# A change to a kernel

A Trainium2 kernel in Tile. Each change is traced through the code before it is run; then its result is given, and at the end why.

## The inputs

From the reference program:

~~~python
kernel_name = 'mk_cond_seq_d4_seqx_r2_1ec00c'
~~~

The reference program's inputs, by name, type and shape:

~~~text
x: float32 [8, 512, 512]
condB_dt: float32 [8]
itok_B_34_63: int32 [8]
fside_Bx16xSxS_0: float32 [8, 16, 512, 512]
itok_B_0_7: int32 [8]
condB_safetyscore: float32 [8]
mask_Bx1xSxS_bk0: bool [8, 1, 512, 512]
L0_cond_A_grid: float32 [2, 512, 512]
L0_cond_B_grid: float32 [3, 512, 512]
L1_cond_W_ada: float32 [512, 1024]
L1_cond_b_ada: float32 [1024]
L1_cond_Wq: float32 [512, 512]
L1_cond_bq: float32 [512]
L1_cond_Wk: float32 [512, 512]
L1_cond_bk: float32 [512]
L1_cond_Wv: float32 [512, 512]
L1_cond_bv: float32 [512]
L1_cond_Wo: float32 [512, 512]
L1_cond_bo: float32 [512]
L1_cond_W1: float32 [512, 2048]
L1_cond_b1: float32 [2048]
L1_cond_W2: float32 [2048, 512]
L1_cond_b2: float32 [512]
L1_cond_g2: float32 [512]
L1_cond_beta2: float32 [512]
L2_cond_Wi: float32 [8, 512, 2048]
L2_cond_bi: float32 [8, 2048]
L2_cond_Wo: float32 [8, 2048, 512]
L2_cond_bo: float32 [8, 512]
L2_cond_gamma: float32 [8, 512]
L2_cond_beta: float32 [8, 512]
L3_cond_U: float32 [512, 32]
L3_cond_V: float32 [512, 32]
L3_cond_safety_bias: float32 [512]
L3_cond_gate_w1: float32 [128, 512]
L3_cond_gate_b1: float32 [128]
L3_cond_gate_w2: float32 [1, 128]
L3_cond_gate_b2: float32 [1]
L3_cond_resp_w: float32 [512, 32]
L3_cond_resp_b: float32 [512]
~~~

## The kernel

This version passes the check below. Parts that the changes do not touch are left out, as marked.

~~~python
import math
from contextlib import ExitStack
import numpy as np
import concourse.bass as bass
import concourse.tile as tile
from concourse import mybir
from concourse.masks import make_identity
from concourse._compat import with_exitstack
F32 = mybir.dt.float32
BF16 = mybir.dt.bfloat16
I32 = mybir.dt.int32
U8 = mybir.dt.uint8
# ... lines 13 to 15 left out
PSUM = bass.MemoryType.PSUM
NB = 8
S = 512
D = 512
P = 128
R = 4
NH = 16
HD = 32
FF = 2048
NJ = FF // P
KC = D // P
RK = 32
NEG = -1.0e30
QSCALE = 1.0 / math.sqrt(HD)
LN_EPS = 1e-5
LN_EPS2 = 1e-12
GS_EPS = 1e-8
@with_exitstack
def fused_kernel(ctx: ExitStack, tc: tile.TileContext, a: dict):
    nc = tc.nc
    const = ctx.enter_context(tc.tile_pool(name="const", bufs=1))
    small = ctx.enter_context(tc.tile_pool(name="small", bufs=4))
    xp = ctx.enter_context(tc.tile_pool(name="xp", bufs=1))
    ident = const.tile([P, P], F32, name="ident")
    make_identity(nc, ident)
    mhalf = const.tile([P, R], F32, name="mhalf")
    nc.gpsimd.memset(mhalf, -0.5)
    phalf = const.tile([P, 1], F32, name="phalf")
    nc.gpsimd.memset(phalf, 0.5)
    sc1 = const.tile([P, KC, NB], F32, name="sc1")
    shift = const.tile([P, KC, NB], F32, name="shift")
    eidx = const.tile([1, NB], I32, name="eidx")
    nc.sync.dma_start(eidx, a["eidx"][None, :])
    sigs = const.tile([P, NB], F32, name="sigs")
    nc.sync.dma_start(sigs, a["safety"][None, :].to_broadcast([P, NB]))
    nc.scalar.activation(sigs, sigs, AF.Sigmoid)
    xt = [xp.tile([P, R, D], F32, name=f"x{b}", tag=f"x{b}") for b in range(NB)]
    def rstd_of(var, eps, n, tag):
        v = small.tile([P, n], F32, name=f"{tag}_v", tag=f"{tag}_v")
        nc.vector.tensor_scalar(v, var, eps, None, ALU.add)
        r = small.tile([P, n], F32, name=f"{tag}_r", tag=f"{tag}_r")
# ... lines 57 to 71 stand in the diff
        nc.sync.dma_start(wada, a["W_ada"].rearrange("(k p) m -> p k m", p=P))
        ti = ep.tile([P, NB], I32, name="ti")
        nc.scalar.dma_start(ti, a["tok"][None, :].to_broadcast([P, NB]))
        freq = ep.tile([P, 2], F32, name="freq")
        nc.scalar.dma_start(freq, a["c_freq"])
        bada = ep.tile([P, 2 * KC], F32, name="bada")
        nc.scalar.dma_start(bada, a["b_ada"])
        tf = ep.tile([P, NB], F32, name="tf")
        nc.vector.tensor_copy(tf, ti)
        nc.vector.tensor_scalar(tf, tf, 40.0, None, ALU.mult)
        ang = ep.tile([P, 2, NB], F32, name="ang")
        for c in range(2):
            nc.vector.tensor_scalar(ang[:, c, :], tf, freq[:, c : c + 1], None, ALU.mult)
        kk = ep.tile([P, 2, NB], F32, name="kk")
        magic = 12582912.0
        nc.vector.tensor_scalar(kk, ang, 1.0 / (2.0 * math.pi), magic, ALU.mult, ALU.add)
        nc.vector.tensor_scalar(kk, kk, magic, None, ALU.subtract)
# ... lines 89 to 95 left out
        sc = ep.tile([P, KC, NB], F32, name="sc")
        nc.scalar.activation(sc[:, 0:2, :], ang, AF.Sin)
        neg = ep.tile([P, 2, NB], F32, name="neg")
# ... lines 99 to 103 left out
        pe = eps_.tile([P, 2 * KC, NB], F32, name="pe")
        for m in range(2 * KC):
            for k in range(KC):
                nc.tensor.matmul(
                    pe[:, m, :], lhsT=wada[:, k, m * P : (m + 1) * P], rhs=sc[:, k, :],
                    start=(k == 0), stop=(k == KC - 1),
                )
        for m in range(KC):
# ... lines 112 to 121 stand in the diff
        cp = ctx.enter_context(tc.tile_pool(name="coef", bufs=1))
        ihalf = cp.tile([P, P], F32, name="ihalf")
        nc.gpsimd.tensor_scalar_mul(ihalf, ident, 0.5)
        inhalf = cp.tile([P, P], F32, name="inhalf")
        nc.gpsimd.tensor_scalar_mul(inhalf, ident, -0.5)
# ... lines 127 to 133 left out
        nc.scalar.dma_start(gw, a["c_ghost"].to_broadcast([P, 16]))
        dth = cp.tile([P, NB], F32, name="dth")
        nc.scalar.dma_start(dth, a["dt"][None, :].to_broadcast([P, NB]))
        nc.vector.tensor_scalar(dth, dth, 0.5, None, ALU.mult)
        xe = cp.tile([2 * NB, D], F32, name="xe")
        def load_halo(t, src):
            nc.sync.dma_start(t[:, 1 : R + 1, :], src.rearrange("(p r) j -> p r j", r=R))
            nc.gpsimd.dma_start(
                t[1:P, 0, :], src[0 : S - R, :].rearrange("(p r) j -> p r j", r=R)[:, R - 1, :]
            )
            nc.gpsimd.dma_start(
                t[0 : P - 1, R + 1, :], src[R:S, :].rearrange("(p r) j -> p r j", r=R)[:, 0, :]
            )
            nc.scalar.dma_start(t[0:1, 0, :], src[0:1, :])
            nc.scalar.dma_start(t[P - 1 : P, R + 1, :], src[S - 1 : S, :])
        def ghost_q(q, rows, tag):
            n = q.shape[0]
            d = small.tile([n, rows, 2], F32, name=f"{tag}_d", tag=f"{tag}_d")
            nc.vector.tensor_tensor(d, q[:, :, 1:513:511], q[:, :, 2:512:509], ALU.subtract)
# ... lines 153 to 155 left out
        def ghost_ab(ga, gb, rows, tag):
            n = ga.shape[0]
            t = small.tile([n, 2, rows, 8], F32, name=f"{tag}_g", tag=f"{tag}_g")
            for i, (u, v) in enumerate(
                ((ga[:, :, 1:5], gb[:, :, 0:4]), (gb[:, :, 508:512], ga[:, :, 509:513]))
            ):
                for k, w in enumerate((u, v)):
                    o = 8 * i + 4 * k
                    nc.vector.tensor_tensor(
                        t[:, i, :, 4 * k : 4 * k + 4],
                        w,
                        gw[:n, None, o : o + 4].to_broadcast([n, rows, 4]),
# ... lines 168 to 171 left out
        with tc.tile_pool(name="raw", bufs=1) as rp:
# ... lines 173 to 175 left out
            b1 = rp.tile([P, R, D], F32, name="b1")
# ... lines 177 to 187 left out
        with tc.tile_pool(name="edge", bufs=1) as gp:
# ... lines 189 to 208 left out
            pp = gp.tile([n, 3, D], F32, name="pp")
# ... lines 210 to 225 left out
            nc.vector.tensor_tensor(s1, ec[:, 11, :], ec[:, 10, :], ALU.subtract)
# ... lines 227 to 230 left out
            nc.vector.tensor_tensor(acc, acc, ga[:, 0, 1:513], ALU.subtract)
            nc.vector.tensor_tensor(acc, acc, gb[:, 0, 0:512], ALU.subtract)
            nc.vector.scalar_tensor_tensor(xe, acc, dte, fe[:, 0, :], ALU.mult, ALU.add)
            nc.vector.tensor_scalar(xe, xe, 0.0, None, ALU.max)
        wp = ctx.enter_context(tc.tile_pool(name="l0", bufs=1))
        ps = ctx.enter_context(tc.tile_pool(name="l0_ps", bufs=2, space=PSUM))
        for b in range(NB):
            f = wp.tile([P, R + 2, D], F32, name=f"f_{b}", tag="f", bufs=2)
            load_halo(f, a["x"][b])
            fc = f[:, 1 : R + 1, :]
            acc = [ps.tile([P, D], F32, name=f"l0_{b}_{r}", tag=f"l0_{r}") for r in range(R)]
            def add(w, rows, first=False, last=False):
                for r in range(R):
                    nc.tensor.matmul(acc[r], lhsT=w, rhs=rows(r), start=first, stop=last)
            q = wp.tile([P, R + 2, 514], F32, name=f"q_{b}", tag="q")
            nc.vector.tensor_tensor(q[:, :, 1:513], b2, f, ALU.mult)
            ghost_q(q, R + 2, "q")
            t = wp.tile([P, R + 2, D], F32, name=f"t_{b}", tag="t")
            nc.vector.tensor_tensor(t, q[:, :, 2:514], q[:, :, 0:512], ALU.subtract)
            add(inhalf, lambda r: t[:, r, :], first=True)
            add(ihalf, lambda r: t[:, r + 2, :])
            for k, (coef, rows) in enumerate(
                ((ce, f[:, 0:R, :]), (cg, f[:, 2 : R + 2, :]), (cc, fc))
            ):
                e = wp.tile([P, R, D], F32, name=f"e_{b}_{k}", tag="e", bufs=2)
                nc.vector.tensor_tensor(e, coef, rows, ALU.mult)
                add(ident, lambda r: e[:, r, :])
            ga = wp.tile([P, R, 513], F32, name=f"ga_{b}", tag="ga")
            gb = wp.tile([P, R, 513], F32, name=f"gb_{b}", tag="gb")
# ... lines 260 to 262 left out
            add(ident, lambda r: ga[:, r, 0:512])
            add(ident, lambda r: gb[:, r, 1:513], last=True)
            x = xt[b]
            for r in range(R):
                nc.vector.scalar_tensor_tensor(
                    x[:, r, :], acc[r], dth[:, b : b + 1], fc[:, r, :], ALU.mult, ALU.add
                )
# ... lines 270 to 277 stand in the diff
        pp = ctx.enter_context(tc.tile_pool(name="ap", bufs=2))
        ps = ctx.enter_context(tc.tile_pool(name="a_ps", bufs=1, space=PSUM))
        pin = tc.keep_in_program_order
        def mm(out, lhsT, rhs, start, stop):
            pin(nc.tensor.matmul(out, lhsT=lhsT, rhs=rhs, start=start, stop=stop))
        def tp(out, src):
# ... lines 284 to 290 stand in the diff
        nc.scalar.dma_start(bqk[:, 1, :], a["bk"])
        bvc = wp.tile([P, KC], F32, name="bvc")
# ... lines 293 to 299 stand in the diff
            mm(pb, bvr[:, k, :], w["Wo"][:, k, :], k == 0, k == KC - 1)
        nc.vector.tensor_tensor(bo, pb, bo, ALU.add)
        mask, x1s, qs, ks, vs, cts = {}, {}, {}, {}, {}, {}
        def load_mask(b, r):
            mu = pp.tile([P, S], U8, name=f"mu_{b}_{r}", tag="mu", bufs=2)
            nc.sync.dma_start(mu, a["mask"][b, 0].rearrange("(p r) k -> r p k", r=R)[r])
            m = pp.tile([P, S], BF16, name=f"mk_{b}_{r}", tag=f"mk{r}", bufs=1)
            pin(nc.scalar.activation(m, mu, AF.Copy, scale=NEG))
            mask[b, r] = m
        def x1_in(b, c):
# ... lines 310 to 316 stand in the diff
                pin(nc.scalar.activation(tv, tr, AF.Identity, bias=h, scale=g))
            else:
                pin(nc.vector.tensor_scalar(tv, tr, g, h, ALU.mult, ALU.add))
            x1s[b, c] = t
        def x1_back(b, r):
            tr = ps.tile([P, KC, P], F32, name=f"xb_{b}_{r}", tag="tr", bufs=2)
            for c in range(KC):
                tp(tr[:, c, :], x1s[b, c][:, r::R])
            pin(
                nc.vector.tensor_tensor(
                    xt[b][:, r, :], tr.rearrange("p c f -> p (c f)"), bo, ALU.add
# ... lines 328 to 334 left out
        def q_block(b, c):
            pr = ps.tile([P, S], F32, name=f"pq_{b}_{c}", tag="m")
# ... lines 337 to 341 left out
            t = pp.tile([P, S], F32, name=f"qt_{b}_{c}", tag="qt")
            pin(
# ... lines 344 to 349 left out
        def k_block(b, c):
            pr = ps.tile([P, S], F32, name=f"pk_{b}_{c}", tag="m")
# ... lines 352 to 356 left out
            t = pp.tile([P, S], F32, name=f"kt_{b}_{c}", tag="kt")
            pin(nc.scalar.activation(t, pr, AF.Identity, bias=bqk[:, 1, c : c + 1]))
            ks[b, c] = t
        def v_block(b, m):
            pr = ps.tile([P, D], F32, name=f"pv_{b}_{m}", tag="m")
            half = block(
                pr,
                lambda k: x1s[b, k][:, m * P : (m + 1) * P],
                lambda k: w["Wv"][:, k, :],
# ... lines 366 to 372 stand in the diff
            o = ps.tile([P, D], F32, name=f"o_{b}_{r}", tag="m")
            half = block(
                o, lambda k: cts[b, k][:, r * P : (r + 1) * P], lambda k: w["Wo"][:, k, :]
            )
# ... lines 377 to 382 stand in the diff
            if t in (0, 4, 8):
                jobs.append(q_block(b, t // 4 + 1))
            elif t in (1, 5, 9):
                jobs.append(k_block(b, t // 4 + 1))
            elif t in (2, 3, 6, 7):
                if b:
                    jobs.append(o_block(b - 1, (2, 3, 6, 7).index(t)))
            elif n < NB:
                if t == 11:
                    jobs.append(q_block(n, 0))
                elif t == 13:
                    jobs.append(k_block(n, 0))
                else:
                    jobs.append(v_block(n, (10, 12, 14, 15).index(t)))
            if n < NB:
                if t == 9:
                    jobs.append(x1_in(n, c) for c in range(KC))
                if t in (11, 12, 13, 14):
# ... lines 401 to 406 stand in the diff
        pts, ctxs = {}, {}
        def load_bias(b, c, r):
            for u in range(2):
                hp = 2 * c + u
                bt = pp.tile([P, 2, S], F32, name=f"bt_{b}_{r}_{hp}", tag="bt", bufs=8)
                nc.sync.dma_start(
                    bt,
                    a["bias"][b, 2 * hp : 2 * hp + 2].rearrange("h (p r) k -> r p h k", r=R)[r],
                )
                bias[b, c, r, u] = bt
        def add_mask(b, c, r):
            for u in range(2):
                bt = bias[b, c, r, u]
                pin(
                    nc.gpsimd.tensor_tensor(
                        bt, bt, mask[b, r][:, None, :].to_broadcast([P, 2, S]), ALU.add
                    )
                )
        def scores(b, c, r):
            for i in range(4):
                s = ps.tile([P, S], F32, name=f"s_{b}_{c}_{r}_{i}", tag=f"s{i}")
# ... lines 428 to 433 left out
            sums[b, c, r] = pp.tile([P, 4], F32, name=f"sums_{b}_{c}_{r}", tag="sums", bufs=8)
        def softmax(b, c, r, u):
            bt = bias[b, c, r, u]
            for i in range(2):
                h = 2 * u + i
                mn = small.tile([P, 1], F32, name=f"mn_{b}_{c}_{r}_{h}", tag=f"mn{h}")
                pin(
# ... lines 441 to 444 left out
                pin(
                    nc.scalar.activation(
                        bt[:, i, :], bt[:, i, :], AF.Exp, bias=mn, scale=-1.0,
                        accum_out=sums[b, c, r][:, h : h + 1],
                    )
                )
        def turned(b, c, r, u):
            bt = bias.pop((b, c, r, u))
            for i in range(2):
# ... lines 454 to 459 left out
                tr = ps.tile([P, KC, P], F32, name=f"tr_{b}_{c}_{r}_{h}", tag="tr", bufs=2)
# ... lines 461 to 468 left out
                ctxs[b, c] = ps.tile([P, R, P], F32, name=f"ctx_{b}_{c}", tag="ctx")
# ... lines 470 to 479 left out
        def inverse(b, c, r):
            rs = small.tile([P, 4], F32, name=f"rs_{b}_{c}_{r}", tag="rs")
            pin(nc.vector.reciprocal(rs, sums.pop((b, c, r))))
            rw = pp.tile([P, 4, HD], F32, name=f"rw_{b}_{c}_{r}", tag="rw", bufs=4)
            pin(nc.scalar.copy(rw, rs[:, :, None].to_broadcast([P, 4, HD])))
            sums["w", b, c, r] = rw
        def divide(b, c):
            rb = ps.tile([P, R, P], F32, name=f"rb_{b}_{c}", tag="tr", bufs=2)
            for r in range(R):
                tp(rb[:, r, :], sums.pop(("w", b, c, r)).rearrange("p h d -> p (h d)"))
            rbs = pp.tile([P, S], F32, name=f"rbs_{b}_{c}", tag="rbs", bufs=1)
            pin(nc.scalar.copy(rbs, rb.rearrange("f r p -> f (r p)")))
            ct = pp.tile([P, S], F32, name=f"ct_{b}_{c}", tag="ct", bufs=5)
            pin(
                nc.vector.tensor_tensor(
                    ct, ctxs.pop((b, c)).rearrange("f r p -> f (r p)"), rbs, ALU.mult
# ... lines 496 to 498 left out
        def drain(jobs):
            for _ in jobs:
                pass
        units = [(b, c, r) for b in range(NB) for c in range(KC) for r in range(R)]
# ... lines 503 to 517 left out
        for i in range(n + 2):
            now = units[i] if i < n else None
            old = units[i - 1] if 1 <= i <= n else None
            two = units[i - 2] if i >= 2 else None
            jobs = fill(now[0], 4 * now[1] + now[2]) if now else iter(())
# ... lines 523 to 525 left out
            for u in range(2):
                if old:
                    turned(*old, u)
                if now:
                    softmax(*now, u)
                next(jobs, None)
            drain(jobs)
            if pair and two[2] == R - 1:
                divide(two[0], two[1])
            if old:
# ... lines 536 to 596 stand in the diff
            nc.vector.tensor_scalar(d, d, GS_EPS, None, ALU.add)
            r = small.tile([n, 1], F32, name="gs_r", tag="gs_r")
# ... lines 599 to 627 stand in the diff
                nc.tensor.transpose(tr[:, c, :], qm[:, c * P : (c + 1) * P], ident[:n, :n])
            qd = ap.tile([P, KC, n], F32, name="qd", tag="qd", bufs=1)
            nc.vector.tensor_copy(qd, tr)
            pg = ps.tile([RK, RK], F32, name="pg", tag="tr")
            for c in range(KC):
                nc.tensor.matmul(
                    pg, lhsT=qd[:, c, RK:n], rhs=qd[:, c, RK:n], start=(c == 0), stop=(c == KC - 1)
                )
            g = ap.tile([RK, RK], F32, name="gram", tag="gram", bufs=1)
            nc.vector.tensor_copy(g, pg)
            ph = ps.tile([RK, RK], F32, name="ph", tag="tr")
            nc.tensor.matmul(ph, lhsT=g, rhs=qm[0:RK, 0:RK], start=True, stop=True)
            h = ap.tile([RK, RK], F32, name="hmat", tag="hmat", bufs=1)
            nc.vector.tensor_copy(h, ph)
            pw = ps.tile([P, KC, RK], F32, name="pw", tag="tr")
            for c in range(KC):
                nc.tensor.matmul(
# ... lines 645 to 696 stand in the diff
        nc.scalar.dma_start(gb1, a["gb1"])
        gw2c = wp.tile([P, 1], F32, name="gw2c")
        nc.scalar.dma_start(gw2c, a["gw2T"])
        gw2 = wp.tile([P, P], F32, name="gw2")
# ... lines 701 to 776 stand in the diff
            nc.vector.tensor_scalar(h1, h1, 0.0, None, ALU.max)
            pz = ps.tile([P, 1], F32, name=f"pz_{b}", tag="tr")
            nc.tensor.matmul(pz, lhsT=gw2, rhs=h1, start=True, stop=True)
# ... lines 780 to 821 stand in the diff
    sel = np.zeros((2 * RK, RK, 2 * RK), np.float32)
    below = np.zeros((2 * RK, RK), np.float32)
    for i in range(RK):
        sel[i, i, :RK] = 1.0
        sel[RK + i, i, RK:] = 1.0
        below[i + 1 : RK, i] = -1.0
        below[RK + i + 1 :, i] = -1.0
    wa, wb = [3.5, -4.5, 2.5, -0.5], [0.5, -1.5, 1.5, -0.5]
    return {
        "c_freq": f.astype(np.float32).reshape(2, P).T,
        "c_sel": sel,
        "c_below": below,
        "c_ghost": np.array([wa + wb + wa[::-1] + wb[::-1]], np.float32),
        "c_sign": np.array([[1.0]] * NB + [[-1.0]] * NB, np.float32),
    }
def lay_out(i):
# ... lines 838 to 841 left out
    for A_, B_ in ((A, B), (A[:, ::-1], B[:, ::-1])):
        sides.append(np.concatenate([A_[0, :3], B_[0, :4], B_[2, :3], A_[1, :1], B_[1, :1]]))
    arrays = {
# ... lines 845 to 847 left out
        "bias": i["fside_Bx16xSxS_0"],
        "eidx": i["itok_B_0_7"],
# ... lines 850 to 853 left out
        "edge_f": np.concatenate([x[:, :4], x[:, : S - 5 : -1]]),
# ... lines 855 to 859 left out
        "b1": columns(i["L1_cond_b1"]),
        "g2": columns(i["L1_cond_g2"]),
        "beta2": columns(i["L1_cond_beta2"]),
        "Wi": i["L2_cond_Wi"],
        "bi": i["L2_cond_bi"].reshape(8, NJ, P).transpose(0, 2, 1),
        "Wo_e": i["L2_cond_Wo"],
        "bo_e": i["L2_cond_bo"],
        "gamma": i["L2_cond_gamma"],
# ... lines 868 to 896 left out
~~~

## The check

Each version is built for the chip and then run in the instruction-level simulator with its race detector on. The run must end, and the outputs must be finite and agree with the reference within bounds. A version can fail by a data race, a semaphore race, a deadlock, NaN or inf, wrong values, a read of memory that it has not written, or a refusal by the build. The simulator fills memory that was never written with NaN and refuses most reads of bytes that still belong to an earlier tile. Tile gives a tile its slot at its first write; tiles of one tag take their slots in the order in which the code first writes them, while other ready work may be reordered; a deadlock over slots is found when the kernel is built.

## Change 1, to the kernel above

~~~diff
--- before.py
+++ after.py
@@ -57,15 +57,16 @@
         nc.gpsimd.tensor_tensor(r, v, mhalf[:, :n], ALU.pow)
         return r
     def layernorm(dst, src, eps, tag):
-        st = small.tile([P, R, 6], F32, name=f"{tag}_st", tag=f"{tag}_st")
-        mv = small.tile([P, R, 2], F32, name=f"{tag}_mv", tag=f"{tag}_mv")
-        for r in range(R):
-            nc.vector.bn_stats(st[:, r, :], src[:, r, :])
+        n = len(src)
+        st = small.tile([P, n, 6], F32, name=f"{tag}_st", tag=f"{tag}_st")
+        mv = small.tile([P, n, 2], F32, name=f"{tag}_mv", tag=f"{tag}_mv")
+        for r in range(n):
+            nc.vector.bn_stats(st[:, r, :], src[r])
             nc.vector.bn_aggr(mv[:, r, :], st[:, r, :])
-        rs = rstd_of(mv[:, :, 1], eps, R, tag)
-        for r in range(R):
+        rs = rstd_of(mv[:, :, 1], eps, n, tag)
+        for r in range(n):
             nc.vector.tensor_scalar(
-                dst[:, r, :], src[:, r, :], mv[:, r, 0:1], rs[:, r : r + 1], ALU.subtract, ALU.mult
+                dst[r], src[r], mv[:, r, 0:1], rs[:, r : r + 1], ALU.subtract, ALU.mult
             )
     with tc.tile_pool(name="emb", bufs=1) as ep, tc.tile_pool(name="emb_ps", bufs=1, space=PSUM) as eps_:
         wada = ep.tile([P, KC, 2 * D], F32, name="wada")
@@ -112,10 +113,19 @@
             nc.vector.tensor_scalar(sc1[:, m, :], pe[:, m, :], bada[:, m : m + 1], 1.0, ALU.add, ALU.add)
             nc.vector.tensor_scalar(shift[:, m, :], pe[:, KC + m, :], bada[:, KC + m : KC + m + 1], None, ALU.add)
     grid_stage(tc, a, const, small, xt, layernorm, ident)
-    attention_stage(tc, a, small, xt, ident, sc1, shift)
+    io = ctx.enter_context(tc.tile_pool(name="io", bufs=1))
+    g2 = const.tile([P, 2, KC], F32, name="g2")
+    nc.scalar.dma_start(g2[:, 0, :], a["g2"])
+    nc.scalar.dma_start(g2[:, 1, :], a["beta2"])
     wl3 = const.tile([P, KC, RK], F32, name="wl3")
-    ffn_stage(tc, a, small, xt, ident, layernorm, phalf, wl3)
-    expert_stage(tc, a, const, small, xt, ident, eidx, sigs, layernorm, wl3)
+    first = attention_stage(tc, a, small, xt, ident, sc1, shift, io, g2, mhalf)
+    mlp_stage(tc, a, small, io, xt, ident, eidx, sigs, layernorm, phalf, wl3, g2, first)
+def w8(pool, name):
+    return pool.tile([P, KC, D], F32, name=name, tag="w8", bufs=4)
+def load_w1(nc, t, a, g):
+    nc.sync.dma_start(t, a["W1"].rearrange("(k p) f -> p k f", p=P)[:, :, g * D : (g + 1) * D])
+def load_w2(nc, t, a, g):
+    nc.sync.dma_start(t, a["W2"][g * D : (g + 1) * D, :].rearrange("(j p) d -> p j d", p=P))
 def grid_stage(tc, a, const, small, xt, layernorm, ident):
     nc = tc.nc
     with ExitStack() as ctx:
@@ -270,8 +280,9 @@
             nc.scalar.activation(x, x, AF.Relu)
             nc.sync.dma_start(x[0:1, 0, :], xe[b : b + 1, :])
             nc.sync.dma_start(x[P - 1 : P, R - 1, :], xe[NB + b : NB + b + 1, :])
-            layernorm(x, x, LN_EPS, "ln0")
-def attention_stage(tc, a, small, xt, ident, sc1, shift):
+            rows = [x[:, r, :] for r in range(R)]
+            layernorm(rows, rows, LN_EPS, "ln0")
+def attention_stage(tc, a, small, xt, ident, sc1, shift, io, g2, mhalf):
     nc = tc.nc
     with ExitStack() as ctx:
         wp = ctx.enter_context(tc.tile_pool(name="aw", bufs=1))
@@ -284,7 +295,7 @@
             pin(nc.tensor.transpose(out, src, ident))
         w = {}
         for n in ("Wq", "Wk", "Wv", "Wo"):
-            w[n] = wp.tile([P, KC, D], F32, name=n)
+            w[n] = w8(io, n)
             nc.sync.dma_start(w[n], a[n].rearrange("(k p) m -> p k m", p=P))
         bqk = wp.tile([P, 2, KC], F32, name="bqk")
         nc.scalar.dma_start(bqk[:, 0, :], a["bq"])
@@ -293,7 +304,7 @@
         nc.scalar.dma_start(bvc, a["bv"].rearrange("(k p) -> p k", p=P))
         bo = wp.tile([P, D], F32, name="bo")
         nc.scalar.dma_start(bo, a["bo"][None, :].to_broadcast([P, D]))
-        bvr = pp.tile([P, KC, P], F32, name="bvr", tag="v0", bufs=2)
+        bvr = io.tile([P, KC, P], F32, name="bvr", tag="v0", bufs=2)
         nc.vector.tensor_copy(bvr, bvc[:, :, None].to_broadcast([P, KC, P]))
         pb = ps.tile([P, D], F32, name="pb", tag="m")
         for k in range(KC):
@@ -310,7 +321,7 @@
             tr = ps.tile([P, R, P], F32, name=f"xtr_{b}_{c}", tag="tr", bufs=2)
             for r in range(R):
                 tp(tr[:, r, :], xt[b][:, r, c * P : (c + 1) * P])
-            t = pp.tile([P, S], F32, name=f"x1_{b}_{c}", tag="x1", bufs=4)
+            t = io.tile([P, S], F32, name=f"x1_{b}_{c}", tag="x1", bufs=4)
             tv = t.rearrange("f (p r) -> f r p", r=R)
             g, h = sc1[:, c, b : b + 1], shift[:, c, b : b + 1]
             if c % 2 == 0:
@@ -366,7 +377,7 @@
             )
             yield half(0)
             yield half(1)
-            t = pp.tile([P, D], F32, name=f"v_{b}_{m}", tag=f"v{m}")
+            t = io.tile([P, D], F32, name=f"v_{b}_{m}", tag=f"v{m}", bufs=2)
             pin(nc.scalar.copy(t, pr))
             vs[b, m] = t
         def o_block(b, r):
@@ -377,6 +388,42 @@
             yield half(0)
             yield half(1)
             pin(nc.vector.tensor_tensor(xt[b][:, r, :], o, xt[b][:, r, :], ALU.add))
+        head, h0, hT0 = {}, {}, {}
+        def head_weights():
+            for n in ("w1_0", "w2_0", "w1_1"):
+                head[n] = w8(io, n)
+                (load_w1 if n[1] == "1" else load_w2)(nc, head[n], a, int(n[3]))
+        def head_stats():
+            st = small.tile([P, R, 6], F32, name="h0_st", tag="h0_st", bufs=1)
+            mv = small.tile([P, R, 2], F32, name="h0_mv", tag="h0_mv", bufs=1)
+            for r in range(R):
+                pin(nc.vector.bn_stats(st[:, r, :], xt[0][:, r, :]))
+                pin(nc.vector.bn_aggr(mv[:, r, :], st[:, r, :]))
+            v = small.tile([P, R], F32, name="h0_v", tag="h0_v", bufs=1)
+            pin(nc.vector.tensor_scalar(v, mv[:, :, 1], LN_EPS, None, ALU.add))
+            rs = small.tile([P, R], F32, name="h0_r", tag="h0_r", bufs=1)
+            pin(nc.gpsimd.tensor_tensor(rs, v, mhalf, ALU.pow))
+            head["mv"], head["rs"] = mv, rs
+        def head_norm(r):
+            mv, rs = head["mv"], head["rs"]
+            h0[r] = io.tile([P, D], F32, name=f"h0_{r}", tag="x1", bufs=4)
+            pin(
+                nc.vector.tensor_scalar(
+                    h0[r], xt[0][:, r, :], mv[:, r, 0:1], rs[:, r : r + 1],
+                    ALU.subtract, ALU.mult,
+                )
+            )
+        def head_turn(c):
+            hT0[c] = io.tile([P, S], F32, name=f"hT0_{c}", tag=f"v{c}", bufs=2)
+            tr = ps.tile([P, R, P], F32, name=f"h0tr_{c}", tag="tr", bufs=2)
+            for r in range(R):
+                tp(tr[:, r, :], h0[r][:, c * P : (c + 1) * P])
+            pin(
+                nc.vector.tensor_scalar(
+                    hT0[c], tr.rearrange("f r p -> f (r p)"), g2[:, 0, c : c + 1],
+                    g2[:, 1, c : c + 1], ALU.mult, ALU.add,
+                )
+            )
         def fill(b, t):
             n = b + 1
             jobs = []
@@ -401,6 +448,12 @@
                     jobs.append(x1_back(n, t - 11) for _ in range(1))
                 if t >= 12:
                     jobs.append(load_mask(n, t - 12) for _ in range(1))
+            elif t == 8:
+                jobs.append(head_stats() for _ in range(1))
+            elif t == 10:
+                jobs.append(head_norm(r) for r in range(R))
+            elif t >= 12:
+                jobs.append(head_turn(t - 12) for _ in range(1))
             for j in jobs:
                 yield from j
         bias, ss, sums = {}, {}, {}
@@ -536,61 +589,74 @@
                 inverse(*old)
             if i + 3 < n:
                 load_bias(*units[i + 3])
+            if now == (NB - 1, 0, 2):
+                head_weights()
             if i + 2 < n:
                 add_mask(*units[i + 2])
             if i + 1 < n:
                 scores(*units[i + 1])
         for r in range(R):
             drain(o_block(NB - 1, r))
-def ffn_units(nc, ps, ap, hT, w1, b1, func, w2, hooks, tag):
-    y = [ps.tile([P, D], F32, name=f"y_{tag}_{r}", tag=f"y{r}", bufs=1) for r in range(R)]
+        head["w2_1"] = w8(io, "w2_1")
+        load_w2(nc, head["w2_1"], a, 1)
+        return head, hT0
+def mlp_units(nc, ps, ap, hT, w1, b1, func, w2, hooks, tag, rows=range(R)):
+    lo, n = rows[0] * P, len(rows) * P
+    y = {r: ps.tile([P, D], F32, name=f"y_{tag}_{r}", tag=f"y{r}", bufs=1) for r in rows}
     acts = {}
     def second(j):
-        for r in range(R):
+        for r in rows:
             nc.tensor.matmul(
-                y[r], lhsT=acts[j][:, r * P : (r + 1) * P], rhs=w2(j),
+                y[r], lhsT=acts[j][:, r * P - lo : (r + 1) * P - lo], rhs=w2(j),
                 start=(j == 0), stop=(j == NJ - 1),
             )
     for j in range(NJ):
         for emit in hooks.get(j, []):
             emit()
-        u = ps.tile([P, S], F32, name=f"u_{tag}_{j}", tag="u")
+        u = ps.tile([P, n], F32, name=f"u_{tag}_{j}", tag="u")
         for k in range(KC):
-            nc.tensor.matmul(u, lhsT=w1(j, k), rhs=hT[:, k, :], start=(k == 0), stop=(k == KC - 1))
-        acts[j] = ap.tile([P, S], F32, name=f"act_{tag}_{j}", tag="act", bufs=3)
+            nc.tensor.matmul(
+                u, lhsT=w1(j, k), rhs=hT[k][:, lo : lo + n], start=(k == 0), stop=(k == KC - 1)
+            )
+        acts[j] = ap.tile([P, n], F32, name=f"act_{tag}_{j}", tag="act", bufs=3)
         nc.scalar.activation(acts[j], u, func, bias=b1[:, j : j + 1])
         if j:
             second(j - 1)
     second(NJ - 1)
     return y
-def ffn_stage(tc, a, small, xt, ident, layernorm, phalf, wl3):
+def mlp_stage(tc, a, small, io, xt, ident, eidx, sigs, layernorm, phalf, wl3, g2, first):
     nc = tc.nc
     with ExitStack() as ctx:
         wp = ctx.enter_context(tc.tile_pool(name="fw", bufs=1))
         ap = ctx.enter_context(tc.tile_pool(name="fa", bufs=2))
         ps = ctx.enter_context(tc.tile_pool(name="f_ps", bufs=2, space=PSUM))
-        w1, w2 = [], []
+        def home(g, name):
+            if g < 2:
+                return w8(io, name)
+            return wp.tile([P, KC, D], F32, name=name, tag="w", bufs=4)
+        head, hT0 = first
+        w1, w2 = [head["w1_0"], head["w1_1"]], [head["w2_0"], head["w2_1"]]
+        for g in (2, 3):
+            w1.append(home(g, f"w1_{g}"))
+            load_w1(nc, w1[g], a, g)
+            w2.append(home(g, f"w2_{g}"))
+            load_w2(nc, w2[g], a, g)
         b1 = wp.tile([P, NJ], F32, name="b1")
         nc.scalar.dma_start(b1, a["b1"])
-        g2 = wp.tile([P, 2, KC], F32, name="g2")
-        nc.scalar.dma_start(g2[:, 0, :], a["g2"])
-        nc.scalar.dma_start(g2[:, 1, :], a["beta2"])
         b2 = wp.tile([P, D], F32, name="b2row")
         nc.scalar.dma_start(b2, a["b2"][None, :].to_broadcast([P, D]))
-        for g in range(4):
-            w1.append(wp.tile([P, KC, D], F32, name=f"w1_{g}"))
-            nc.sync.dma_start(w1[g], a["W1"].rearrange("(k p) f -> p k f", p=P)[:, :, g * D : (g + 1) * D])
-            w2.append(wp.tile([P, KC, D], F32, name=f"w2_{g}"))
-            nc.sync.dma_start(w2[g], a["W2"][g * D : (g + 1) * D, :].rearrange("(j p) d -> p j d", p=P))
         n = 2 * RK
         qm = wp.tile([n, D], F32, name="qm")
-        nc.sync.dma_start(qm[0:RK, :], a["UT"])
-        nc.sync.dma_start(qm[RK:n, :], a["VT"])
-        sel = wp.tile([n, RK, n], F32, name="sel")
-        nc.sync.dma_start(sel, a["c_sel"])
+        nc.scalar.dma_start(qm[0:RK, :], a["UT"])
+        nc.scalar.dma_start(qm[RK:n, :], a["VT"])
         below = wp.tile([n, RK], F32, name="below")
-        nc.sync.dma_start(below, a["c_below"])
-        gs = {}
+        nc.scalar.dma_start(below, a["c_below"])
+        qbs = {}
+        def square(src, other, tag):
+            junk = ap.tile([n, D], F32, name=f"junk_{tag}", tag="junk", bufs=1)
+            s = small.tile([n, 1], F32, name=f"{tag}_s", tag=f"{tag}_s")
+            nc.vector.tensor_tensor_reduce(junk, src, other, 1.0, 0.0, ALU.mult, ALU.add, s)
+            return s
         def inverse_norm(n2):
             d = small.tile([n, 1], F32, name="gs_d", tag="gs_d")
             nc.gpsimd.tensor_tensor(d, n2, phalf[:n], ALU.pow)
@@ -599,29 +665,23 @@
             nc.vector.reciprocal(r, d)
             return r
         def gs_a(i):
-            pq = ps.tile([n, D], F32, name=f"pq_{i}", tag="tr")
-            nc.tensor.matmul(pq, lhsT=sel[:, i, :], rhs=qm, start=True, stop=True)
             qb = ap.tile([n, D], F32, name=f"qb_{i}", tag="qb", bufs=1)
-            nc.scalar.copy(qb, pq)
-            junk = ap.tile([n, D], F32, name=f"junk_{i}", tag="junk", bufs=1)
-            n2 = small.tile([n, 1], F32, name=f"n2_{i}", tag="gs_n2")
-            nc.scalar.activation(junk, qb, AF.Square, accum_out=n2)
-            junk2 = ap.tile([n, D], F32, name=f"junk2_{i}", tag="junk2", bufs=1)
-            dot = small.tile([n, 1], F32, name=f"dot_{i}", tag="gs_dot")
-            nc.vector.tensor_tensor_reduce(junk2, qm, qb, 1.0, 0.0, ALU.mult, ALU.add, dot)
-            gs[i] = qb, n2, dot
+            for o in (0, RK):
+                nc.gpsimd.dma_start(
+                    qb[o : o + RK, :], qm[o + i : o + i + 1, None, :].to_broadcast([1, RK, D])
+                )
+            qbs[i] = qb
         def gs_b(i):
-            qb, n2, dot = gs.pop(i)
+            qb = qbs.pop(i)
+            n2 = square(qb, qb, "gn")
+            dot = square(qm, qb, "gd")
             r = inverse_norm(n2)
             al = small.tile([n, 1], F32, name=f"al_{i}", tag="gs_al")
             nc.vector.tensor_scalar(al, dot, r, r, ALU.mult, ALU.mult)
             nc.vector.tensor_tensor(al, al, below[:, i : i + 1], ALU.mult)
             nc.vector.scalar_tensor_tensor(qm, qb, al, qm, ALU.mult, ALU.add)
         def low_rank():
-            junk = ap.tile([n, D], F32, name="junk_f", tag="junk", bufs=1)
-            n2 = small.tile([n, 1], F32, name="n2_f", tag="gs_n2")
-            nc.scalar.activation(junk, qm, AF.Square, accum_out=n2)
-            r = inverse_norm(n2)
+            r = inverse_norm(square(qm, qm, "gn"))
             nc.vector.tensor_scalar(qm, qm, r, None, ALU.mult)
             tr = ps.tile([P, KC, n], F32, name="qtr", tag="tr")
             for c in range(KC):
@@ -645,52 +705,29 @@
                     pw[:, c, :], lhsT=qm[0:RK, c * P : (c + 1) * P], rhs=h, start=True, stop=True
                 )
             nc.vector.tensor_copy(wl3, pw)
-        hTs = {}
-        def norm(b):
-            h = ap.tile([P, R, D], F32, name=f"h_{b}", tag="h")
-            layernorm(h, xt[b], LN_EPS, "ln1")
-            hTs[b] = h
+        hs, hTs = {}, {0: hT0}
+        def add_b2(b):
             nc.gpsimd.tensor_tensor(
                 xt[b], xt[b], b2[:, None, :].to_broadcast([P, R, D]), ALU.add
             )
+        def norm(b):
+            h = [io.tile([P, D], F32, name=f"h_{b}_{r}", tag="x1", bufs=4) for r in range(R)]
+            layernorm(h, [xt[b][:, r, :] for r in range(R)], LN_EPS, "ln1")
+            hs[b] = h
+            add_b2(b)
         def turn(b):
-            h = hTs[b]
-            hT = ap.tile([P, KC, S], F32, name=f"hT_{b}", tag="hT")
+            h, hT = hs.pop(b), []
             for c in range(KC):
+                t = io.tile([P, S], F32, name=f"hT_{b}_{c}", tag=f"v{c}", bufs=2)
                 tr = ps.tile([P, R, P], F32, name=f"htr_{b}_{c}", tag="tr")
                 for r in range(R):
-                    nc.tensor.transpose(tr[:, r, :], h[:, r, c * P : (c + 1) * P], ident)
+                    nc.tensor.transpose(tr[:, r, :], h[r][:, c * P : (c + 1) * P], ident)
                 nc.vector.tensor_scalar(
-                    hT[:, c, :], tr.rearrange("f r p -> f (r p)"), g2[:, 0, c : c + 1],
+                    t, tr.rearrange("f r p -> f (r p)"), g2[:, 0, c : c + 1],
                     g2[:, 1, c : c + 1], ALU.mult, ALU.add,
                 )
+                hT.append(t)
             hTs[b] = hT
-        norm(0)
-        turn(0)
-        for b in range(NB):
-            hooks = {}
-            for s in range(4):
-                i = 4 * b + s
-                hooks.setdefault(4 * s + 1, []).append(lambda i=i: gs_a(i))
-                hooks.setdefault(4 * s + 3, []).append(lambda i=i: gs_b(i))
-            if b + 1 < NB:
-                hooks.setdefault(4, []).append(lambda: norm(b + 1))
-                hooks.setdefault(10, []).append(lambda: turn(b + 1))
-            y = ffn_units(
-                nc, ps, ap, hTs.pop(b),
-                lambda j, k: w1[j // 4][:, k, (j % 4) * P : (j % 4 + 1) * P], b1,
-                AF.Gelu_apprx_sigmoid, lambda j: w2[j // 4][:, j % 4, :], hooks, f"f{b}",
-            )
-            for r in range(R):
-                nc.vector.tensor_tensor(xt[b][:, r, :], y[r], xt[b][:, r, :], ALU.add)
-        low_rank()
-def expert_stage(tc, a, const, small, xt, ident, eidx, sigs, layernorm, wl3):
-    nc = tc.nc
-    with ExitStack() as ctx:
-        wp = ctx.enter_context(tc.tile_pool(name="ew", bufs=1))
-        ep = ctx.enter_context(tc.tile_pool(name="eww", bufs=4))
-        ap = ctx.enter_context(tc.tile_pool(name="ea", bufs=2))
-        ps = ctx.enter_context(tc.tile_pool(name="e_ps", bufs=2, space=PSUM))
         gw1 = wp.tile([P, KC, P], F32, name="gw1")
         nc.scalar.dma_start(gw1, a["gw1T"].rearrange("(k p) m -> p k m", p=P))
         gb1 = wp.tile([P, 1], F32, name="gb1")
@@ -701,76 +738,106 @@
         nc.vector.tensor_copy(gw2, gw2c.to_broadcast([P, P]))
         gb2 = wp.tile([P, 1], F32, name="gb2")
         nc.scalar.dma_start(gb2, a["gb2"][None, :].to_broadcast([P, 1]))
-        rw = wp.tile([RK + 1, D], F32, name="rw")
-        nc.scalar.dma_start(rw[0:RK, :], a["respT"])
-        nc.scalar.dma_start(rw[RK : RK + 1, :], a["resp_b"][None, :])
-        sb = wp.tile([RK + 1, D], F32, name="sb")
-        nc.scalar.dma_start(sb[RK : RK + 1, :], a["safety_bias"][None, :])
-        nc.vector.tensor_tensor(rw[RK : RK + 1, :], rw[RK : RK + 1, :], sb[RK : RK + 1, :], ALU.add)
+        rw = wp.tile([P, D], F32, name="rw")
+        for r in range(R):
+            nc.scalar.dma_start(rw[r * RK : (r + 1) * RK, :], a["respT"])
+        rb = wp.tile([P, D], F32, name="rb")
+        nc.scalar.dma_start(rb, a["resp_b"][None, :].to_broadcast([P, D]))
+        sb = ap.tile([P, D], F32, name="sb", tag="bo_e")
+        nc.scalar.dma_start(sb, a["safety_bias"][None, :].to_broadcast([P, D]))
+        nc.vector.tensor_tensor(rb, rb, sb, ALU.add)
+        ones = wp.tile([P, P], F32, name="ones")
+        nc.gpsimd.memset(ones, 0.0)
+        for r in range(R):
+            nc.gpsimd.memset(ones[r * RK : r * RK + 1, :], 1.0)
         weights = {}
         def load(b):
             e = nc.sync.value_load(eidx[0:1, b : b + 1], min_val=0, max_val=7)
             one = bass.ds(e, 1)
             bi = ap.tile([P, NJ], F32, name=f"bi_{b}", tag="bi")
             nc.sync.dma_start(bi, a["bi"][one].rearrange("o p j -> p (o j)"))
-            wi, wo = [], []
-            for g in range(4):
-                wi.append(ep.tile([P, KC, D], F32, name=f"wi_{b}_{g}", tag="wi"))
-                nc.sync.dma_start(
-                    wi[g],
-                    a["Wi"][one, :, g * D : (g + 1) * D].rearrange("o (k p) f -> p (o k) f", p=P),
-                )
-                wo.append(ep.tile([P, KC, D], F32, name=f"wo_{b}_{g}", tag="wo"))
-                nc.sync.dma_start(
-                    wo[g],
-                    a["Wo_e"][one, g * D : (g + 1) * D, :].rearrange("o (j p) d -> p (o j) d", p=P),
-                )
             rows = []
             for n in ("bo_e", "gamma", "beta"):
                 t = ap.tile([P, D], F32, name=f"{n}_{b}", tag=n)
                 nc.sync.dma_start(t, a[n][one, :].to_broadcast([P, D]))
                 rows.append(t)
-            weights[b] = bi, wi, wo, rows
+            cols = ap.tile([P, 2, KC], F32, name=f"cols_{b}", tag="cols")
+            for i, n in enumerate(("gamma", "beta")):
+                nc.sync.dma_start(cols[:, i, :], a[n][one, :].rearrange("o (k p) -> p (o k)", p=P))
+            wi, wo = [], []
+            for g in range(4):
+                wi.append(home(g, f"wi_{b}_{g}"))
+                nc.sync.dma_start(
+                    wi[g],
+                    a["Wi"][one, :, g * D : (g + 1) * D].rearrange("o (k p) f -> p (o k) f", p=P),
+                )
+                wo.append(home(g, f"wo_{b}_{g}"))
+                nc.sync.dma_start(
+                    wo[g],
+                    a["Wo_e"][one, g * D : (g + 1) * D, :].rearrange("o (j p) d -> p (o j) d", p=P),
+                )
+            weights[b] = bi, wi, wo, rows, cols
         xT = {}
-        def turn(b):
-            t = ap.tile([P, KC, S], F32, name=f"xT_{b}", tag="xT")
+        def expert_turn(b):
+            xT[b] = []
             for c in range(KC):
+                t = io.tile([P, S], F32, name=f"xT_{b}_{c}", tag=f"v{c}", bufs=2)
                 tr = ps.tile([P, R, P], F32, name=f"etr_{b}_{c}", tag="tr")
                 for r in range(R):
                     nc.tensor.transpose(tr[:, r, :], xt[b][:, r, c * P : (c + 1) * P], ident)
-                nc.vector.tensor_copy(t[:, c, :], tr.rearrange("f r p -> f (r p)"))
-            xT[b] = t
+                nc.vector.tensor_copy(t, tr.rearrange("f r p -> f (r p)"))
+                xT[b].append(t)
             bo = weights[b][3][0]
             nc.gpsimd.tensor_tensor(xt[b], xt[b], bo[:, None, :].to_broadcast([P, R, D]), ALU.add)
-        feats = {}
-        def tail_norm(b):
-            x = xt[b]
-            gamma, beta = weights[b][3][1:]
-            layernorm(x, x, LN_EPS2, "ln2")
-            nc.vector.tensor_tensor(x, x, gamma[:, None, :].to_broadcast([P, R, D]), ALU.mult)
-            nc.gpsimd.tensor_tensor(x, x, beta[:, None, :].to_broadcast([P, R, D]), ALU.add)
-        def tail_feats(b):
-            pooled = small.tile([P, KC], F32, name=f"pool_{b}", tag="pool")
+        outs = {}
+        def tail_norm(b, rows):
+            if b not in outs:
+                outs[b] = dict(
+                    o=ap.tile([P, R, D], F32, name=f"o_{b}", tag="o", bufs=1),
+                    ft=ap.tile([P, P], F32, name=f"ft_{b}", tag="ft"),
+                    pooled=[],
+                )
+            o, gamma = outs[b]["o"], weights[b][3][1]
+            xs = [xt[b][:, r, :] for r in rows]
+            layernorm(xs, xs, LN_EPS2, "ln2")
+            m = slice(rows[0], rows[-1] + 1)
+            nc.vector.tensor_tensor(
+                o[:, m, :], xt[b][:, m, :], gamma[:, None, :].to_broadcast([P, len(rows), D]),
+                ALU.mult,
+            )
+        def tail_turn(b, rows):
+            cols = weights[b][4]
+            pooled = small.tile([P, KC], F32, name=f"pool_{b}_{rows[0]}", tag="pool")
+            outs[b]["pooled"].append(pooled)
+            n = len(rows)
             ys = []
             for c in range(KC):
-                tr = ps.tile([P, R, P], F32, name=f"ytr_{b}_{c}", tag="tr")
-                for r in range(R):
-                    nc.tensor.transpose(tr[:, r, :], xt[b][:, r, c * P : (c + 1) * P], ident)
-                ys.append(ap.tile([P, S], F32, name=f"yT_{b}_{c}", tag="yT", bufs=4))
+                tr = ps.tile([P, n, P], F32, name=f"ytr_{b}_{rows[0]}_{c}", tag="tr")
+                for i, r in enumerate(rows):
+                    nc.tensor.transpose(tr[:, i, :], xt[b][:, r, c * P : (c + 1) * P], ident)
+                ys.append(io.tile([P, n, P], F32, name=f"yT_{b}_{rows[0]}_{c}", tag="x1", bufs=4))
                 nc.scalar.activation(
-                    ys[c], tr.rearrange("f r p -> f (r p)"), AF.Copy,
+                    ys[c], tr, AF.Identity, bias=cols[:, 1, c : c + 1], scale=cols[:, 0, c : c + 1],
                     accum_out=pooled[:, c : c + 1],
                 )
-            pf = ps.tile([RK, S], F32, name=f"pf_{b}", tag="tr")
+            pf = ps.tile([P, P], F32, name=f"pf_{b}_{rows[0]}", tag="tr")
             for c in range(KC):
-                nc.tensor.matmul(pf, lhsT=wl3[:, c, :], rhs=ys[c], start=(c == 0), stop=(c == KC - 1))
-            ft = ap.tile([RK + 1, S], F32, name=f"ft_{b}", tag="ft")
-            nc.gpsimd.memset(ft[RK : RK + 1, :], 1.0)
-            nc.vector.tensor_copy(ft[0:RK, :], pf)
+                for i, r in enumerate(rows):
+                    nc.tensor.matmul(
+                        pf[r * RK : (r + 1) * RK, :], lhsT=wl3[:, c, :], rhs=ys[c][:, i, :],
+                        start=(c == 0), stop=(c == KC - 1),
+                    )
+            m = slice(rows[0] * RK, (rows[-1] + 1) * RK)
+            nc.vector.tensor_copy(outs[b]["ft"][m, :], pf[m, :])
+        def gate(b):
+            pooled = outs[b]["pooled"]
+            if len(pooled) > 1:
+                nc.vector.tensor_tensor(pooled[0], pooled[0], pooled[1], ALU.add)
             pg = ps.tile([P, 1], F32, name=f"pg_{b}", tag="tr")
             for c in range(KC):
                 nc.tensor.matmul(
-                    pg, lhsT=gw1[:, c, :], rhs=pooled[:, c : c + 1], start=(c == 0), stop=(c == KC - 1)
+                    pg, lhsT=gw1[:, c, :], rhs=pooled[0][:, c : c + 1],
+                    start=(c == 0), stop=(c == KC - 1),
                 )
             h1 = small.tile([P, 1], F32, name=f"h1_{b}", tag="h1")
             nc.vector.tensor_scalar(h1, pg, 1.0 / S, gb1, ALU.mult, ALU.add)
@@ -780,42 +847,90 @@
             st = small.tile([P, 1], F32, name=f"st_{b}", tag="st")
             nc.scalar.activation(st, pz, AF.Sigmoid, bias=gb2)
             nc.vector.tensor_tensor(st, st, sigs[:, b : b + 1], ALU.mult)
-            feats[b] = ft, st
+            outs[b]["st"] = st
+        def add_beta(b):
+            o, st, beta = outs[b]["o"], outs[b]["st"], weights[b][3][2]
+            nc.vector.scalar_tensor_tensor(beta, rb, st, beta, ALU.mult, ALU.add)
+            nc.gpsimd.tensor_tensor(o, o, beta[:, None, :].to_broadcast([P, R, D]), ALU.add)
         def tail_out(b):
-            ft, st = feats.pop(b)
-            o = ap.tile([P, R, D], F32, name=f"o_{b}", tag="o", bufs=1)
+            t = outs.pop(b)
+            o, ft, st = t["o"], t["ft"], t["st"]
+            last = b == NB - 1
             for r in range(R):
-                po = ps.tile([P, D], F32, name=f"po_{b}_{r}", tag="tr")
-                nc.tensor.matmul(
-                    po, lhsT=ft[:, r * P : (r + 1) * P], rhs=rw, start=True, stop=True
-                )
-                nc.vector.scalar_tensor_tensor(
-                    o[:, r, :], po, st, xt[b][:, r, :], ALU.mult, ALU.add
-                )
-            nc.gpsimd.dma_start(a["out"][b].rearrange("(p r) f -> p r f", r=R), o)
-        load(0)
-        turn(0)
+                po = ps.tile([P, D], F32, name=f"po_{b}_{r}", tag="u" if last and r % 2 else "tr")
+                m = slice(r * RK, (r + 1) * RK)
+                nc.tensor.matmul(po, lhsT=ft[m, :], rhs=rw[m, :], start=True, stop=not last)
+                if last:
+                    nc.tensor.matmul(po, lhsT=ones[m, :], rhs=rb[m, :], start=False, stop=True)
+                nc.vector.scalar_tensor_tensor(o[:, r, :], po, st, o[:, r, :], ALU.mult, ALU.add)
+                if last and r % 2:
+                    nc.sync.dma_start(
+                        a["out"][b].rearrange("(p r) f -> p r f", r=R)[:, r - 1 : r + 1, :],
+                        o[:, r - 1 : r + 1, :],
+                    )
+            if not last:
+                nc.gpsimd.dma_start(a["out"][b].rearrange("(p r) f -> p r f", r=R), o)
+        def at(hooks, j, f, *args):
+            hooks.setdefault(j, []).append(lambda: f(*args))
+        add_b2(0)
         for b in range(NB):
             hooks = {}
+            if b == NB - 1:
+                at(hooks, 1, load, 0)
+                at(hooks, 10, expert_turn, 0)
+            for s in range(4):
+                at(hooks, 4 * s, gs_a, 4 * b + s)
+                at(hooks, 4 * s + 2, gs_b, 4 * b + s)
             if b + 1 < NB:
-                hooks.setdefault(10, []).append(lambda: turn(b + 1))
-            if b:
-                hooks.setdefault(2, []).append(lambda: tail_norm(b - 1))
-                hooks.setdefault(7, []).append(lambda: tail_feats(b - 1))
-                hooks.setdefault(12, []).append(lambda: tail_out(b - 1))
-            bi, wi, wo, rows = weights[b]
-            if b + 1 < NB:
-                hooks.setdefault(1, []).insert(0, lambda: load(b + 1))
-            y = ffn_units(
-                nc, ps, ap, xT.pop(b),
-                lambda j, k: wi[j // 4][:, k, (j % 4) * P : (j % 4 + 1) * P], bi,
-                AF.Gelu, lambda j: wo[j // 4][:, j % 4, :], hooks, f"e{b}",
+                at(hooks, 4, norm, b + 1)
+                at(hooks, 10, turn, b + 1)
+            y = mlp_units(
+                nc, ps, ap, hTs.pop(b),
+                lambda j, k: w1[j // 4][:, k, (j % 4) * P : (j % 4 + 1) * P], b1,
+                AF.Gelu_apprx_sigmoid, lambda j: w2[j // 4][:, j % 4, :], hooks, f"f{b}",
             )
             for r in range(R):
                 nc.vector.tensor_tensor(xt[b][:, r, :], y[r], xt[b][:, r, :], ALU.add)
-        tail_norm(NB - 1)
-        tail_feats(NB - 1)
-        tail_out(NB - 1)
+        every = range(R)
+        for b in range(NB):
+            hooks = {}
+            last = b == NB - 1
+            if b == 0:
+                at(hooks, 2, low_rank)
+            else:
+                at(hooks, 2, tail_norm, b - 1, every)
+                at(hooks, 6, tail_turn, b - 1, every)
+                at(hooks, 8, gate, b - 1)
+                at(hooks, 9, add_beta, b - 1)
+                at(hooks, 12, tail_out, b - 1)
+            if not last:
+                at(hooks, 1, load, b + 1)
+                at(hooks, 10, expert_turn, b + 1)
+            bi, wi, wo = weights[b][:3]
+            for rows in (range(0, 2), range(2, 4)) if last else (every,):
+                if rows[0]:
+                    hooks = {}
+                    at(hooks, 2, tail_norm, b, range(0, 2))
+                    at(hooks, 6, tail_turn, b, range(0, 2))
+                y = mlp_units(
+                    nc, ps, ap, xT[b],
+                    lambda j, k: wi[j // 4][:, k, (j % 4) * P : (j % 4 + 1) * P], bi,
+                    AF.Gelu, lambda j: wo[j // 4][:, j % 4, :], hooks, f"e{b}_{rows[0]}", rows,
+                )
+                for r in rows:
+                    nc.vector.tensor_tensor(xt[b][:, r, :], y[r], xt[b][:, r, :], ALU.add)
+        b = NB - 1
+        o, beta = outs[b]["o"], weights[b][3][2]
+        nc.gpsimd.tensor_tensor(
+            o[:, 0:2, :], o[:, 0:2, :], beta[:, None, :].to_broadcast([P, 2, D]), ALU.add
+        )
+        tail_norm(b, range(2, 4))
+        tail_turn(b, range(2, 4))
+        nc.vector.tensor_tensor(
+            o[:, 2:4, :], o[:, 2:4, :], beta[:, None, :].to_broadcast([P, 2, D]), ALU.add
+        )
+        gate(b)
+        tail_out(b)
 def shape_constants():
     half = D // 2
     f = np.exp(np.arange(half, dtype=np.float32) * np.float32(-math.log(10000.0) / (half - 1)))
~~~

### Trace

1. The diff, hunk by hunk.
- `layernorm` takes lists of row views; `small` tiles get length `n`.
- New pool `io` (tags `w8`×4, `v0..v3`×2, `x1`×4); `g2` moves to `const`.
- Attention weights, `bvr`, `x1`, `v{m}` move from `wp`/`pp` to `io`.
- `head_weights`, `head_stats`, `head_norm`, `head_turn` run in the last attention batch; `fill` gains an `elif`.
- FFN and expert stages merge into `mlp_stage`; weights go through `home` (`w8` or `w`).
- `gs_a` becomes two gpsimd DMAs; the squares move to VectorE.
- Expert tail: `rw` repeated four times, `rb`, `ones`, `cols`, `pf` as column blocks, `po` as row blocks, batch 7 in two halves.

2. `w8` slots. `Wq, Wk, Wv, Wo` fill four. `head_weights()` runs at `now == (NB - 1, 0, 2)`, t=2. Are weights still needed then? `q_block(7, 2)` and `q_block(7, 3)` come at t=4 and 8, and k blocks at 5 and 9, so `Wq` and `Wk` are live. `Wv` was last read by v blocks of n=7 at t=15 of b=6. Slots are assigned at first write and releases follow all accessors, so `w1_0` can take `Wv`'s slot, and `w2_0` and `w1_1` wait for `Wq` and `Wk`. These DMAs are not wrapped in `pin`, so the bias loads on sync, which have their own slots, can be scheduled ahead. `w2_1` is emitted after the last `o_block`, the last reader of `Wo`. No cycle.

3. Head tiles on tag `x1`. `h0[0..3]` need all four slots at t=10. `x1_7_c` is last read by `k_block(7, 3)` at t=9, drained by `drain(jobs)` before. For these slots, pinned vector work thus waits only on earlier PE work. The stats at t=8 read `xt[0]`, complete since `o_block(0, ·)` at b=1, t≤7.

4. Head tiles on `v{c}`. At t=12..15, `hT0[c]` needs the slot of `v_6_c`, whose last reader is `values(6, 3, 1)` at iteration (7,0,1). `v_7_c` keeps the other slot. `tr` is written and evacuated inside one job. The transfer `hTs = {0: hT0}` is a dict over c, indexed `hT[k]`: legal. The mean/rstd formula is `layernorm`'s, with `mhalf` [P,4]. `add_b2(0)` comes after `hT0` was made, as `norm` orders it for other batches.

5. `fill` with n=8: `elif t == 8` pairs with `if n < NB`, so it runs only at b=7. The earlier `elif n < NB` excludes v/q/k work.

6. SBUF in `mlp_stage`, bytes per partition: `xt` 65536; `io` 32768+16384+8192=57344. `wp`: 32768+64+2048+2048+128+2048+32+32+512+32+2048+2048+512=44320. `ap`: act 6144, junk 2048, qb 2048, qd 1024, gram and hmat 256, three row tags 12288, bi 128, cols 64, o 8192, ft 1024 = 33216. Sum 200416. Known `const` is about 1440, giving 201856 against roughly 212992, leaving 11136 for `small`. Three layernorm tags take about 2304, scalars about 2000, ghost tiles a few KiB, some on left-out lines. It appears to fit, though the total cannot be closed exactly.

7. PSUM: `tr` 2 + `u` 2 + `y0..y3` 4 = 8 banks. Attention tags gain none.

8. Does mlp weight rotation lock? `load(0)` at j=1 of FFN b=7 requests `w8` slots; `w1_0` is last read at j=3, `w2_0` by `second(3)` at j=4, others later. None of those matmuls needs the new load. Middle trip b=3: `load(4)` takes `gamma_2`'s slot, read by `tail_norm(2)` at j=2; `cols_2` is released at j=6, `beta_2` at j=9. Even with sync in order, those releases need only `load(3)` and older data.

9. `v{c}` in the mlp: `turn(b+1)` at j=10 writes the slot of batch b-1; `expert_turn(0)` in FFN b=7 takes `hT_6`'s. `xt[0]` had its FFN sum at b=0. The `x1` slots pass from h to yT after `turn(7)`.

10. `gs_a`: the destination is `qb[o : o + RK, :]`, [32,512]; the source is `qm[...].to_broadcast([1, RK, D])`, one partition, step 0 over 32. Is this legal? The source repeats, which the Trainium skill's DMA page allows, and its partition comes from dim 0 with the zero step staying in the row. Element counts agree, 16384. The shapes differ in rank; whether the builder demands equal shapes is not shown and stays a risk. Values: rows 0–31 hold `qm[i]`, rows 32–63 `qm[32+i]`, as `sel` gave. Tile orders the DMA after `gs_b(i-1)` wrote `qm`. Hooks 4s and 4s+2 give i=0..31 in order; `low_rank` follows in expert b=0, j=2, before `tail_turn(0)` in b=1.

11. `pf`: four groups with `start=(c == 0)` open in one bank, output partitions 32r..32r+31. Does one start clear another's bits? The skill's PSUM page puts the zero region at bank × quadrant and calls groups in different quadrants independent. Each slice is one quadrant. K=128 is one row tile throughout, so no row-tile collision. For rows 2–3 only partitions 64–127 are copied, and only those were written.

12. `po`: K=32 at partition 32r, `lhsT` and `rhs` both start there. Different row tiles of one tiling mode must not write one bank × quadrant together. Each `po` has its own tile, and slot reuse waits on the VectorE read. For b=7 the `ones` matmul uses the same row tile; its rows are zero except the first, so it adds `rb` once. `ones` starts at 0/32/64/96.

13. Algebra: for b<7, `beta += rb*st`, then o = x·gamma + beta + st·features. For b=7, st·(features+rb) plus plain beta. Both equal the old formula. Identity with `scale=gamma` and `bias=beta` makes ys the final x before pooling; `cols` uses index k·128+p, matching `c * P`.

14. Batch 7 halves: `lo`=0 then 256, n=256; `acts[j]` is indexed `r * P - lo`, 0 or 128. `ft_7` and `o_7` are first written in the second half at j=2, after `tail_out(6)` at j=12 of the first. `pooled` has two entries, summed in `gate`. o rows 0–1 get beta on gpsimd, rows 2–3 on vector, each after the gamma product. Both parts of `ft` are written before `tail_out`.

15. Names: `load` uses `n` locally, so the outer n=64 stays for `inverse_norm`. `sb` borrows tag `bo_e`, released once `rb` is summed, before `bo_e_1` needs a slot.

16. Weighing: no certain fault was found. The riskiest new access is the rank-different broadcast DMA into `qb`, with the inexact `small` total next; both would be build refusals. The riskiest reuse, `w8` while `Wq` is live, closes on release after all accessors and unpinned loads. The forecast is a pass.

Verdict before the run: it passes the check (chance of passing: 73 in 100).

### Result

The version passed the check.

## Why change 1 passed

A near version failed with a data race:

~~~text
PsumBankConflict: PSUM bank conflict (core 0): PE WRITE(po_7_1_16496) and the earlier PE WRITE(po_7_1_16496) both use PSUM bank 4, partitions 0-31, and nothing orders them: the earlier instruction is PE instruction #7425 and engine PE is only synchronized with PE instructions through #7420. PSUM collision: two Tensor Engine matmuls from different row tiles (stationary operands at SBUF partitions 32 and 0, tiling mode 32x128) write the same PSUM bank quadrant (partitions 0-127 and 0-127) without ordering. The PE array runs different row tiles of one tiling mode concurrently; on trn2 this is NRT error 1004 (PSUM_COLLISION) at 4 or more fp32 columns per matmul and silently wrong sums at 1-2 col [cut]
~~~

From that version to this one:

~~~diff
--- before.py
+++ after.py
@@ -747,6 +747,8 @@
         nc.scalar.dma_start(sb, a["safety_bias"][None, :].to_broadcast([P, D]))
         nc.vector.tensor_tensor(rb, rb, sb, ALU.add)
-        ones = wp.tile([1, P], F32, name="ones")
-        nc.gpsimd.memset(ones, 1.0)
+        ones = wp.tile([P, P], F32, name="ones")
+        nc.gpsimd.memset(ones, 0.0)
+        for r in range(R):
+            nc.gpsimd.memset(ones[r * RK : r * RK + 1, :], 1.0)
         weights = {}
         def load(b):
@@ -860,5 +862,5 @@
                 nc.tensor.matmul(po, lhsT=ft[m, :], rhs=rw[m, :], start=True, stop=not last)
                 if last:
-                    nc.tensor.matmul(po, lhsT=ones, rhs=rb[0:1, :], start=False, stop=True)
+                    nc.tensor.matmul(po, lhsT=ones[m, :], rhs=rb[m, :], start=False, stop=True)
                 nc.vector.scalar_tensor_tensor(o[:, r, :], po, st, o[:, r, :], ALU.mult, ALU.add)
                 if last and r % 2:
~~~

The easiest place to break is the last batch's `po`, which two matmuls accumulate. `lhsT=ft[m, :]` with `rhs=rw[m, :]` has K=32 and starts at partition 32r. Unless something orders the two, a second matmul of the same tiling mode must use the same row tile. `lhsT=ones[m, :], rhs=rb[m, :]` does: both operands start at 32r too. `ones` is cleared, then `nc.gpsimd.memset(ones[r * RK : r * RK + 1, :], 1.0)` sets one row per block. The 32-row product therefore adds `rb` once, not 32 times.

The near version used a `[1, P]` `ones` and `rb[0:1, :]`, both at partition 0. For r=0 the two matmuls shared a row tile. For r=1 they did not, and the message names exactly that: `po_7_1`, stationary operands at partitions 32 and 0, bank 4, no ordering between PE instructions. Its `start=False` gave no order.

The deciding rule is in the message and in the Trainium skill's PSUM page: different row tiles of one tiling mode may not write one bank × quadrant at the same time, and software must order them.

`pf` carries the other risk, four `start` groups in one bank. `pf[r * RK : (r + 1) * RK, :]` gives each its own quadrant, and the PSUM page clears bits per bank × quadrant. K=128 keeps them all in one row tile.

On a chip. No chip run of this version is shown, and a pass in the simulator leaves that open.

The trace in hindsight. The forecast was right. Step 12 decided it: it named the row-tile rule and the common start of `ft[m, :]` and `ones[m, :]`, the very point where the near version failed. Step 14 is false in "`ft_7` and `o_7` are first written in the second half at j=2": that holds for `o_7` only. `ft_7` is first written by `tail_turn` at j=6; `tail_norm` only creates its tile. The conclusion stands, since `ft` has two slots. The sums of step 6 recount to 200416, 201856 and 11136. The pass settles its open `small` total and step 10's doubt about the broadcast DMA's shapes, for the build and simulator. Step 4's last reader of `v_6_c` rests on left-out context matmul lines.

To carry over. When a matmul with small K is added to an accumulation group, check that its operands start in the same row tile as the others of its tiling mode writing that bank × quadrant, unless something orders them. If one-row operands are widened to match, check that the extra rows of one of the two are zero.
